# A change to a kernel

A Trainium2 kernel in Tile. Each change is traced through the code before it is run; then its result is given, and at the end why.

## The inputs

The reference program's inputs, by name, type and shape:

~~~text
x: float32 [4, 256, 56, 56]
L0_conv_w1: float32 [32, 256]
L0_conv_b1: float32 [32]
L0_conv_w2: float32 [32, 256]
L0_conv_b2: float32 [32]
L0_conv_w3: float32 [256, 256]
L0_conv_b3: float32 [256]
L0_conv_wp: float32 [2, 2]
L0_conv_bp: float32 [2]
L0_conv_bn1_g: float32 [34]
L0_conv_bn1_b: float32 [34]
L0_conv_bn1_m: float32 [34]
L0_conv_bn1_v: float32 [34]
L0_conv_cw1: float32 [32, 34]
L0_conv_bn2_g: float32 [32]
L0_conv_bn2_b: float32 [32]
L0_conv_bn2_m: float32 [32]
L0_conv_bn2_v: float32 [32]
L0_conv_cw2: float32 [32, 32]
L0_conv_cb2: float32 [32]
L1_attn_qkv_w: float32 [768, 256]
L1_attn_qkv_b: float32 [768]
L1_attn_proj_w: float32 [256, 256]
L1_attn_proj_b: float32 [256]
L1_ffn_attention_mask: float32 [8, 1, 1, 4096]
L1_ffn_wr: float32 [256, 1]
L1_ffn_br: float32 [1]
L1_ffn_w1: float32 [256, 1024]
L1_ffn_b1: float32 [1024]
L1_ffn_w2: float32 [1024, 256]
L1_ffn_b2: float32 [256]
~~~

## The kernel

This version passes the check below. Parts that the changes do not touch are left out, as marked.

~~~python
from contextlib import ExitStack
import concourse.bass as bass
import concourse.tile as tile
from concourse import mybir
from concourse._compat import with_exitstack
F32 = mybir.dt.float32
BF16 = mybir.dt.bfloat16
F32R = mybir.dt.float32r
AF = mybir.ActivationFunctionType
ALU = mybir.AluOpType
AX = mybir.AxisListType
PSUM = bass.MemoryType.PSUM
DRAM = bass.MemoryType.DRAM
P = 128
NB = 4
C = 256
H = W = 56
HW = H * W
KS = 7
PAD = 3
KK = KS * KS
WP = W + 2 * PAD
REL = 32
SH = 8
BN_EPS = GN_EPS = 1e-5
LN_EPS = 1e-5
NH = 8
DH = 32
SCALE = DH**-0.5
CSHIFT = 5.0
FF = 4 * C
TOPK = int(0.5 * HW) - 1
# ... lines 33 to 42 stand in the diff
COL = {name: i for i, name in enumerate(COLS)}
def view(t, offset, dims):
    return bass.AP(t.tensor, t.offset + offset, [list(t.ap[0])] + [list(d) for d in dims])
def bn_affine(nc, pool, par, n, eps, tag):
    s = pool.tile([n, 1], F32, tag=f"{tag}s", name=f"{tag}s")
    nc.scalar.activation(s, par[:, 3:4], AF.Sqrt, bias=eps)
    nc.vector.reciprocal(s, s)
    nc.vector.tensor_tensor(s, s, par[:, 0:1], ALU.mult)
    t = pool.tile([n, 1], F32, tag=f"{tag}t", name=f"{tag}t")
# ... lines 52 to 315 stand in the diff
        nc.tensor.matmul(p[:, 0, :n], mean_w, src[:, c], start=c == 0, stop=c == 1)
    xc = pool.tile([P, 2, width], F32, tag="ln_xc", name=f"ln_xc_{at}")
    nc.vector.tensor_tensor(
        xc[:, :, :n], src, p[:, 0:1, :n].to_broadcast([P, 2, n]), ALU.subtract
    )
    nc.scalar.activation(dst, xc[:, :, :n], AF.Square)
    for c in range(2):
        nc.tensor.matmul(p[:, 1, :n], mean_w, dst[:, c], start=c == 0, stop=c == 1)
    rs = pool.tile([P, 1, width], F32, tag="ln_rs", name=f"ln_rs_{at}")
    nc.scalar.activation(rs[:, 0, :n], p[:, 1, :n], AF.Sqrt, bias=eps)
    nc.vector.reciprocal(rs[:, 0, :n], rs[:, 0, :n])
# ... lines 327 to 335 stand in the diff
    const = ctx.enter_context(tc.tile_pool(name="attn_const", bufs=1))
    tp = ctx.enter_context(tc.tile_pool(name="t", bufs=1))
    lnp = ctx.enter_context(tc.tile_pool(name="attn_ln", bufs=3))
    kp = ctx.enter_context(tc.tile_pool(name="kphi", bufs=2))
    qp = ctx.enter_context(tc.tile_pool(name="q", bufs=1))
    smp = ctx.enter_context(tc.tile_pool(name="attn_small", bufs=2))
    sqp = ctx.enter_context(tc.tile_pool(name="sq", bufs=3))
    outp = ctx.enter_context(tc.tile_pool(name="attn_out", bufs=2))
    mm = ctx.enter_context(tc.tile_pool(name="attn_mm", bufs=1, space=PSUM))
    ftp = ctx.enter_context(tc.tile_pool(name="attn_ft", bufs=2, space=PSUM))
    accp = ctx.enter_context(tc.tile_pool(name="attn_acc", bufs=1, space=PSUM))
    HR = DH // 2
    par = const.tile([P, len(COLS)], F32, name="apar")
    nc.sync.dma_start(par, d["par"])
    col = lambda name: par[:, COL[name] : COL[name] + 1]
    ident = const.tile([P, P], F32, name="aident")
    nc.sync.dma_start(ident, d["ident"])
    wkv = const.tile([P, 2, 2, 2 * P], F32, name="wkv")
    nc.sync.dma_start(wkv, d["kv_wT"].rearrange("(c p) g o -> p c g o", p=P))
    wq = const.tile([P, 2, C], F32, name="wq")
    nc.sync.dma_start(wq, d["q_wT"].rearrange("(c p) o -> p c o", p=P))
    wo = const.tile([P, 2, C], F32, name="wo")
    nc.sync.dma_start(wo, d["proj_wT"].rearrange("(c p) o -> p c o", p=P))
    kvb = const.tile([P, 2, 2, P], F32, name="kvb")
    nc.sync.dma_start(kvb, d["kv_b"].to_broadcast([P, 2, 2, P]))
    nc.vector.tensor_scalar(kvb[:, :, 0], kvb[:, :, 0], SCALE, None, ALU.mult)
    eps = const.tile([P, 1], F32, name="aeps")
    nc.vector.memset(eps, LN_EPS)
# ... lines 364 to 368 left out
    with tc.tile_pool(name="attn_load", bufs=1) as lp:
        for i, (dst, name, n) in enumerate(
            ((psel, "pair_sum", 8), (psel16, "pair_sum16", 2), (hbc, "head_bc", 4))
        ):
            x = lp.tile([P, n, P], F32, name=f"al{i}")
            nc.sync.dma_start(x, d[name].rearrange("n p o -> p n o"))
            nc.vector.tensor_copy(dst, x)
    bd = [[const.tile([P, P], F32, name=f"bd{i}_{g}") for i in range(3)] for g in range(2)]
# ... lines 377 to 382 left out
    for b in range(NB):
        xn = tp.tile([P, 2, HW], F32, tag="xn", name=f"xn{b}")
        for m in range(NT):
            mn = min(P, HW - m * P)
            f = slice(m * P, m * P + mn)
            at = f"{b}_{m}"
            if m % 4 == 0:
                n = min(4 * P, HW - m * P)
                t = lnp.tile([P, 2, 4 * P], F32, tag="t", name=f"t_{at}", bufs=2)
                nc.sync.dma_start(
                    t[:, :, :n], xs[b, :, m * P : m * P + n].rearrange("(c p) f -> p c f", p=P)
                )
            p = mm.tile([P, 2, P], F32, tag="mm", name=f"tt_{at}")
            for c in range(2):
                nc.tensor.transpose(p[:mn, c], t[:, c, m % 4 * P : m % 4 * P + mn], ident)
            st = lnp.tile([P, 6], F32, tag="st", name=f"st_{at}")
            nc.vector.bn_stats(st[:mn], p[:mn].rearrange("p c f -> p (c f)"))
            mv = lnp.tile([P, 2], F32, tag="mv", name=f"mv_{at}")
            nc.vector.bn_aggr(mv[:mn], st[:mn])
            rs = lnp.tile([P, 1], F32, tag="rs", name=f"rs_{at}")
            nc.scalar.activation(rs[:mn], mv[:mn, 1:2], AF.Sqrt, bias=eps[:mn])
            nc.vector.reciprocal(rs[:mn], rs[:mn])
            xt = lnp.tile([P, 2, P], F32, tag="xt", name=f"xt_{at}")
            nc.vector.tensor_scalar(
                xt[:mn], p[:mn], mv[:mn, 0:1], rs[:mn], ALU.subtract, ALU.mult
            )
            p = mm.tile([P, 2, P], F32, tag="mm", name=f"tx_{at}")
            for c in range(2):
                nc.tensor.transpose(p[:, c, :mn], xt[:mn, c], ident[:mn, :mn])
            nc.scalar.activation(xn[:, :, f], p[:, :, :mn], AF.Copy)
        oT = tp.tile([P, 2, HW], F32, tag="oT", name=f"oT{b}")
        for g in range(2):
            bg = f"{b}_{g}"
            acc = accp.tile([P, 2, 512], F32, tag="T", name=f"T_{bg}")
            GO = 512 - DH - 1
            for m in range(NT):
                mn = min(P, HW - m * P)
                f = slice(m * P, m * P + mn)
                at = f"{bg}_{m}"
                p = mm.tile([P, 2, P], F32, tag="mm", name=f"kv_{at}")
                for c in range(2):
                    nc.tensor.matmul(
                        p[:mn].rearrange("p c f -> p (c f)"), xn[:, c, f], wkv[:, c, g],
# ... lines 426 to 430 left out
                nc.vector.scalar_tensor_tensor(
                    phi[:mn, :, :DH], p[:mn, 0].rearrange("p (h i) -> p h i", i=DH), SCALE,
                    kvb[:mn, g, 0].rearrange("p (h i) -> p h i", i=DH), ALU.mult, ALU.add,
                )
                nc.vector.tensor_tensor(v[:mn], p[:mn, 1], kvb[:mn, g, 1], ALU.add)
                nc.gpsimd.tensor_copy(phi[:mn, :, K0 : K0 + DH], phi[:mn, :, :DH])
                for eng, h0, h1 in ((nc.vector, 0, 3), (nc.gpsimd, 3, 4)):
                    e = phi[:mn, h0:h1]
                    eng.tensor_tensor(
                        view(e, KR, [[NF, h1 - h0], [DH, 17], [1, DH]]),
                        view(e, 0, [[NF, h1 - h0], [0, 17], [1, DH]]),
                        view(e, 0, [[NF, h1 - h0], [1, 17], [1, DH]]),
                        ALU.mult,
                    )
                for i, (o, n) in enumerate(((K0, NA), (K0 + NA, NBF))):
                    for h in range(4):
                        r = slice(h * DH, (h + 1) * DH)
                        nc.tensor.matmul(
                            acc[r, i, :n], v[:mn, r], phi[:mn, h, o : o + n],
                            start=m == 0, stop=i == 1 and m == NT - 1,
                        )
                for h in range(4):
                    r = slice(h * DH, (h + 1) * DH)
                    nc.tensor.matmul(
                        acc[r, 0, GO:], phi[:mn, h, :DH], phi[:mn, h, K0 : K0 + DH + 1],
                        start=False, stop=m == NT - 1,
                    )
            lo = smp.tile([P, 2 * DH], F32, tag="lo", name=f"lo_{bg}")
# ... lines 459 to 495 left out
            p = mm.tile([P, 4, P], F32, tag="mm", name=f"tm_{bg}")
# ... lines 497 to 500 left out
            p = mm.tile([P, P], F32, tag="mm", name=f"tl_{bg}")
# ... lines 502 to 512 left out
                p = mm.tile([P, CH], F32, tag="mm", name=f"pq_{at}")
# ... lines 514 to 525 left out
                p = mm.tile([P, CH], F32, tag="mm", name=f"py_{at}")
# ... lines 527 to 568 left out
            ahead = squares(*steps[0])
            for i_step, (q, j) in enumerate(steps):
# ... lines 571 to 573 left out
                if i_step + 1 < len(steps):
                    ahead = squares(*steps[i_step + 1])
# ... lines 576 to 586 left out
                pr = mm.tile([P, CH], F32, tag="mm", name=f"pr_{at}")
# ... lines 588 to 603 left out
                p = mm.tile([P, CH], F32, tag="mm", name=f"po_{b}_{q}_{c}")
# ... lines 605 to 614 left out
def ffn_layer(ctx: ExitStack, tc: tile.TileContext, d, ts: bass.AP, out: bass.AP):
    nc = tc.nc
    const = ctx.enter_context(tc.tile_pool(name="ffn_const", bufs=1))
    tp = ctx.enter_context(tc.tile_pool(name="ft", bufs=2))
    up = ctx.enter_context(tc.tile_pool(name="u", bufs=2))
    rp = ctx.enter_context(tc.tile_pool(name="rank", bufs=2))
    lnp = ctx.enter_context(tc.tile_pool(name="ffn_ln", bufs=2))
    hp = ctx.enter_context(tc.tile_pool(name="h", bufs=2))
    cp = ctx.enter_context(tc.tile_pool(name="cmp", bufs=4))
    mm = ctx.enter_context(tc.tile_pool(name="ffn_mm", bufs=2, space=PSUM))
    ps1 = ctx.enter_context(tc.tile_pool(name="ffn_ps1", bufs=2, space=PSUM))
    ps2 = ctx.enter_context(tc.tile_pool(name="ffn_ps2", bufs=1, space=PSUM))
    par = const.tile([P, len(COLS)], F32, name="fpar")
    nc.sync.dma_start(par, d["par"])
    col = lambda name: par[:, COL[name] : COL[name] + 1]
    w1 = const.tile([P, 2, FF], F32, name="fw1")
    nc.sync.dma_start(w1, d["ffn_w1"].rearrange("(c p) o -> p c o", p=P))
    w2 = const.tile([P, FF // P, C], F32, name="fw2")
    nc.sync.dma_start(w2, d["ffn_w2"].rearrange("(c p) o -> p c o", p=P))
    ident = const.tile([P, P], F32, name="fident")
    nc.sync.dma_start(ident, d["ident"])
# ... lines 636 to 638 left out
    nc.vector.memset(mean_w, 1.0 / C)
    eps = const.tile([P, 1], F32, name="feps")
    nc.vector.memset(eps, LN_EPS)
# ... lines 642 to 644 left out
    for c in range(2):
        nc.vector.tensor_copy(wr[:, c], col(f"wr_{c}").to_broadcast([P, P]))
    full = HW // P
    for b in range(NB):
        t = tp.tile([P, 2, HW], F32, tag="t", name=f"ft{b}")
        u = up.tile([P, 2, HW], F32, tag="u", name=f"u{b}")
        wrow = rp.tile([P, HW], F32, tag="wrow", name=f"wrow{b}")
        for q in range(NCH):
            f = slice(q * CH, (q + 1) * CH)
            nc.sync.dma_start(t[:, :, f], ts[b, :, f].rearrange("(c p) f -> p c f", p=P))
        for q in range(NCH):
            f = slice(q * CH, (q + 1) * CH)
            at = f"f{b}_{q}"
            layer_norm(nc, mm, lnp, mean_w, eps, t[:, :, f], u[:, :, f], CH, CH, at)
# ... lines 659 to 661 left out
            nc.scalar.activation(wrow[:, f], p[:, :CH], AF.Identity, bias=col("br"))
            nc.gpsimd.tensor_tensor(t[:, :, f], t[:, :, f], u[:, :, f], ALU.add)
        wcol = rp.tile([P, NT], F32, tag="wcol", name=f"wcol{b}")
        for m in range(0, full, 8):
            e = min(full, m + 8)
            diag = rp.tile([P, 8, P], F32, tag="diag", name=f"diag{b}_{m}", bufs=1)
            nc.vector.tensor_tensor(
                diag[:, : e - m], wrow[:, m * P : e * P].rearrange("p (t f) -> p t f", f=P),
                ident.unsqueeze(1).to_broadcast([P, e - m, P]), ALU.mult,
            )
            nc.vector.tensor_reduce(wcol[:, m:e], diag[:, : e - m], AX.X, ALU.add)
        if full < NT:
            n = HW - full * P
            last = rp.tile([P, 8, P], F32, tag="diag", name=f"last{b}", bufs=1)
            nc.vector.tensor_tensor(
                last[:n, 0, :n], wrow[:n, full * P :], ident[:n, :n], ALU.mult
            )
            nc.vector.tensor_reduce(wcol[:n, full:], last[:n, 0, :n], AX.X, ALU.add)
        for q in range(NCH):
            f0, f1 = q * CH, (q + 1) * CH
            at = f"{b}_{q}"
            pr = ps1.tile([P, 512], F32, tag="ps1", name=f"pr_{at}")
            for m in range(NT):
                m0 = m * P
                mn = min(P, HW - m0)
                before = cp.tile([P, CH], BF16, tag="cmp", name=f"cmp_{at}_{m}")
# ... lines 688 to 697 left out
                if a < z:
                    eq = cp.tile([P, P], BF16, tag="eq", name=f"eq_{at}_{m}")
                    nc.vector.scalar_tensor_tensor(
                        eq[:mn, : z - a], wrow[:mn, a:z], wj, later[:mn, a - m0 : z - m0],
                        ALU.is_le, ALU.mult,
# ... lines 703 to 707 left out
                nc.tensor.matmul(
                    pr[:, :CH], ones[:mn], before[:mn], start=m == 0, stop=m == NT - 1
                )
            mw = cp.tile([P, CH], F32, tag="mw", name=f"mw_{at}", bufs=2)
            nc.vector.scalar_tensor_tensor(
                mw, pr[:, :CH], float(TOPK), wrow[:, f0:f1], ALU.is_lt, ALU.mult
            )
            h = hp.tile([P, FF // P, CH], F32, tag="h", name=f"h_{at}")
            for k in range(0, FF // P, 2):
                p = mm.tile([P, 2, 512], F32, tag="mm", name=f"ph_{at}_{k}")
                for i in range(2):
                    for c in range(2):
                        nc.tensor.matmul(
                            p[:, i, :CH], w1[:, c, (k + i) * P : (k + i + 1) * P],
                            u[:, c, f0:f1], start=c == 0, stop=c == 1,
                        )
                    nc.scalar.activation(
                        h[:, k + i], p[:, i, :CH], AF.Gelu_apprx_tanh, bias=col(f"fb1_{k + i}")
# ... lines 726 to 728 left out
            for c in range(2):
                for k in range(FF // P):
                    nc.tensor.matmul(
                        p[:, c, :CH], w2[:, k, c * P : (c + 1) * P], h[:, k],
                        start=k == 0, stop=k == FF // P - 1,
                    )
                nc.vector.scalar_tensor_tensor(
                    y[:, c], p[:, c, :CH], col(f"fb2_{c}"), mw, ALU.add, ALU.mult
                )
            nc.vector.tensor_tensor(y, y, t[:, :, f0:f1], ALU.add)
            nc.sync.dma_start(out[b, :, f0:f1].rearrange("(c p) f -> p c f", p=P), y)
def tile_hybrid(tc: tile.TileContext, d, out: bass.AP):
    with tc.tile_pool(name="scratch", bufs=1, space=DRAM) as dram:
        xs = dram.tile([NB, C, HW], F32, name="xs")
        ts = dram.tile([NB, C, HW], F32, name="ts")
        conv_layer(tc, d, xs)
        attn_layer(tc, d, xs, ts)
        ffn_layer(tc, d, ts, out)
def layouts(inputs):
    import numpy as np
    f = lambda k: np.asarray(inputs[k])
    c = lambda k: f(f"L0_conv_{k}")
    rep = lambda a: np.tile(a, NB)
    cols = {}
# ... lines 753 to 763 stand in the diff
    halves("fb1", f("L1_ffn_b1"), 8)
    halves("fb2", f("L1_ffn_b2"))
    cols["br"] = np.tile(f("L1_ffn_br"), P)
    halves("wr", f("L1_ffn_wr")[:, 0])
    def diag(w):
        out = np.zeros((P, P), np.float32)
        for n in range(NB):
            out[n * REL : (n + 1) * REL, n * REL : (n + 1) * REL] = w.T
        return out
# ... lines 773 to 778 stand in the diff
    head_sum = (i[:, None] // DH == np.arange(DH)[None, :] // (DH // 4)).astype(np.float32)
    head_bc = np.stack(
        [(i[:, None] == DH * q + 8 * (i[None, :] // DH)).astype(np.float32) for q in range(4)]
    )
    def pair_sums():
        s = np.zeros((2, 4, 2, 2, DH, 4, DH), np.float32)
        for e in range(2):
            for r in range(DH // 2):
                for a in range(DH):
                    s[e, r // 4, :, e, a, r % 4, a] = 1
                    s[e, r // 4, :, e, (a + r) % DH, r % 4, a] = 1
        return s.reshape(8, P, P)
    def pair_sums16():
        s = np.zeros((2, 2, 2, DH, 2, 2, DH), np.float32)
        for t in range(2):
            for e in range(2):
                for a in range(DH):
                    s[t, :, e, a, t, e, a] = 1
                    s[t, :, e, (a + DH // 2) % DH, t, e, a] = 1
        return s.reshape(2, P, P)
    g = np.arange(P) // (C // 32)
    cw1 = c("cw1")
    return {
        "x": f("x").reshape(NB, C, HW),
        "par": np.stack([cols[k] for k in COLS], axis=1),
        "par_pos": np.repeat(
            np.stack([c(f"bn1_{k}")[REL:] for k in "gbmv"], axis=1), KK, axis=0
        ),
        "ident": np.eye(P, dtype=np.float32),
        "gavg": (g[:, None] == g[None, :]).astype(np.float32) / np.float32(C // 32),
        "later": (np.arange(P)[None, :] > np.arange(P)[:, None]).astype(np.float32),
        "loc": np.stack(
            [
                np.broadcast_to(reflected(W)[None, :], (WP, WP)),
                np.broadcast_to(reflected(H)[:, None], (WP, WP)),
            ]
# ... lines 815 to 825 stand in the diff
        "q_wT": f("L1_attn_qkv_w")[:C].T,
        "pair_sum": pair_sums(),
        "pair_sum16": pair_sums16(),
        "head_sum": head_sum,
        "head_bc": head_bc,
        "proj_wT": f("L1_attn_proj_w").T,
        "ffn_w1": f("L1_ffn_w1"),
        "ffn_w2": f("L1_ffn_w2"),
    }
def kernel(**inputs):
    import numpy as np
    import concourse.bacc as bacc
    from concourse.bass_utils import run_bass_kernel_spmd
    nc = bacc.Bacc("TRN2", target_bir_lowering=False, num_devices=1)
    arrays, d = {}, {}
    for name, a in layouts(inputs).items():
        a = np.ascontiguousarray(a)
        arrays[f"in_{name}"] = a
        d[name] = nc.dram_tensor(
            f"in_{name}", a.shape, mybir.dt.from_np(a.dtype), kind="ExternalInput"
        ).ap()
    out = nc.dram_tensor("out", (NB, C, HW), F32, kind="ExternalOutput").ap()
# ... lines 848 to 850 left out
    return r.results[0]["out"].reshape(NB, C, H, W)
~~~

## The check

Each version is built for the chip and then run in the instruction-level simulator with its race detector on. The run must end, and the outputs must be finite and agree with the reference within bounds. A version can fail by a data race, a semaphore race, a deadlock, NaN or inf, wrong values, a read of memory that it has not written, or a refusal by the build. The simulator fills memory that was never written with NaN and refuses most reads of bytes that still belong to an earlier tile. Tile gives a tile its slot at its first write; tiles of one tag take their slots in the order in which the code first writes them, while other ready work may be reordered; a deadlock over slots is found when the kernel is built.

## Change 1, to the kernel above

~~~diff
--- before.py
+++ after.py
@@ -33,10 +33,14 @@
 CH = 8 * W
 NCH = HW // CH
 NT = (HW + P - 1) // P
+UR = 4
+UF = UR * W
+NU = H // UR
+NR = 2 * KS
 COLS = (
     [f"bn1_{k}" for k in "gbmv"]
     + [f"bn2_{k}" for k in "gbmv"]
-    + ["b1", "b2", "cb2", "b3_0", "b3_1", "q_0", "q_1", "k_0", "k_1", "pb_0", "pb_1"]
+    + ["b12", "cb2", "b3_0", "b3_1", "q_0", "q_1", "k_0", "k_1", "pb_0", "pb_1"]
     + [f"fb1_{i}" for i in range(8)]
     + ["fb2_0", "fb2_1", "br", "wr_0", "wr_1"]
 )
@@ -52,264 +56,330 @@
     nc.vector.tensor_tensor(t, s, par[:, 2:3], ALU.mult)
     nc.vector.tensor_tensor(t, par[:, 1:2], t, ALU.subtract)
     return s, t
+def split(nc, h, l, x):
+    nc.vector.tensor_copy(h, x)
+    nc.gpsimd.tensor_tensor(l, x, h.bitcast(F32), ALU.subtract)
 @with_exitstack
 def conv_layer(ctx: ExitStack, tc: tile.TileContext, d, xs: bass.AP):
     nc = tc.nc
     x = d["x"]
     const = ctx.enter_context(tc.tile_pool(name="conv_const", bufs=1))
     dram = ctx.enter_context(tc.tile_pool(name="conv_dram", bufs=1, space=DRAM))
-    x3d = dram.tile([P, SH, H, WP], F32, name="x3d")
+    RW = SH * WP
+    x3d = [dram.tile([WP, REL, RW], F32, name=f"x3d{n}") for n in range(NB)]
+    a1d = [dram.tile([REL, HW], F32, name=f"a1d{n}") for n in range(NB)]
+    a2d = [dram.tile([REL, WP * WP + PAD], F32, name=f"a2d{n}") for n in range(NB)]
     ppd = dram.tile([2, WP, WP], F32, name="ppd")
-    posd = dram.tile([2, KK, HW], F32, name="posd")
+    phl = dram.tile([2, 2, KS, KS, HW], F32, name="phl")
+    posd = dram.tile([NU, REL, NR, UF], F32, name="posd")
     par = const.tile([P, len(COLS)], F32, name="par")
     nc.sync.dma_start(par, d["par"])
     pposs = const.tile([2 * KK, 4], F32, name="pposs")
     nc.scalar.dma_start(pposs, d["par_pos"])
-    ident = const.tile([P, P], F32, name="ident")
-    nc.scalar.dma_start(ident, d["ident"])
     gavg = const.tile([P, P], F32, name="gavg")
     nc.scalar.dma_start(gavg, d["gavg"])
-    w12 = const.tile([P, 2, 2, REL], F32, name="w12")
-    nc.scalar.dma_start(w12[:, 0], d["w1T"].rearrange("(c p) o -> p c o", p=P))
-    nc.scalar.dma_start(w12[:, 1], d["w2T"].rearrange("(c p) o -> p c o", p=P))
+    w12 = const.tile([P, 2, 2 * REL], F32, name="w12")
+    nc.scalar.dma_start(w12, d["w12T"].rearrange("(c p) o -> p c o", p=P))
     w3 = const.tile([P, 2, C], F32, name="w3")
     nc.scalar.dma_start(w3, d["w3T"].rearrange("(c p) o -> p c o", p=P))
     cw1 = const.tile([P, P], F32, name="cw1")
     nc.scalar.dma_start(cw1, d["cw1_diag"])
-    cw1p = const.tile([2, P], F32, name="cw1p")
-    nc.scalar.dma_start(cw1p, d["cw1_pos"])
     cw2 = const.tile([P, P], F32, name="cw2")
     nc.scalar.dma_start(cw2, d["cw2_diag"])
+    stk = const.tile([P, 2, REL], F32, name="stk")
+    nc.scalar.dma_start(stk, d["stack"])
     eps = const.tile([P, 1], F32, name="eps")
     nc.vector.memset(eps, GN_EPS)
+    cw1p = const.tile([P, P], F32R, name="cw1p")
     col = lambda name: par[:, COL[name] : COL[name] + 1]
-    a1 = const.tile([P, HW], F32, name="a1")
-    a2 = const.tile([P, WP, WP], F32, name="a2")
+    s1, t1 = bn_affine(nc, const, par[:, 0:4], P, eps, "bn1")
+    s2, t2 = bn_affine(nc, const, par[:, 4:8], P, eps, "bn2")
+    sh = const.tile([P, 1], F32, name="sh")
+    nc.vector.tensor_tensor(sh, s1, col("b12"), ALU.mult)
+    nc.vector.tensor_tensor(sh[:REL], sh[:REL], t1[:REL], ALU.add)
     with ExitStack() as pre:
-        xp = pre.enter_context(tc.tile_pool(name="x", bufs=NB))
-        sp = pre.enter_context(tc.tile_pool(name="pre_small", bufs=2))
-        stp = pre.enter_context(tc.tile_pool(name="stag", bufs=2))
-        ps = pre.enter_context(tc.tile_pool(name="pre_psum", bufs=4, space=PSUM))
-        pss = pre.enter_context(tc.tile_pool(name="pre_psum_small", bufs=2, space=PSUM))
-        xn = []
-        for n in range(NB):
-            t = xp.tile([P, 2, HW], F32, tag="x", name=f"x{n}")
-            for c in range(2):
-                eng = nc.sync if c == 0 else nc.scalar
-                eng.dma_start(t[:, c], x[n, c * P : (c + 1) * P])
-            xn.append(t)
-        s1, t1 = bn_affine(nc, const, par[:, 0:4], P, eps, "bn1")
-        s2, t2 = bn_affine(nc, const, par[:, 4:8], P, eps, "bn2")
-        sh1 = const.tile([P, 1], F32, name="sh1")
-        nc.vector.tensor_scalar(sh1, s1, col("b1"), t1, ALU.mult, ALU.add)
-        sh2 = const.tile([P, 1], F32, name="sh2")
-        nc.vector.tensor_scalar(sh2, s1, col("b2"), None, ALU.mult)
-        with tc.tile_pool(name="pos", bufs=1) as pp:
-            wp = pp.tile([2, 2], F32, name="wp")
-            nc.sync.dma_start(wp, d["wpT"])
-            bp = pp.tile([2, 1], F32, name="bp")
-            nc.sync.dma_start(bp, d["bp"])
-            ppf = ppd.rearrange("j h w -> j (h w)")
-            for i in range(0, WP * WP, CH):
-                n = min(CH, WP * WP - i)
-                loc = pp.tile([2, CH], F32, tag="loc", name=f"loc{i}", bufs=3)
-                nc.sync.dma_start(loc[:, :n], d["loc"][:, i : i + n])
-                pst = pss.tile([P, CH], F32, tag="small", name=f"pst{i}")
-                nc.tensor.matmul(pst[:2, :n], wp, loc[:, :n], start=True, stop=True)
-                pt = pp.tile([2, CH], F32, tag="pt", name=f"pt{i}", bufs=3)
-                nc.scalar.activation(pt[:, :n], pst[:2, :n], AF.Identity, bias=bp)
-                nc.sync.dma_start(ppf[:, i : i + n], pt[:, :n])
-            cen = pp.tile([2 * KK, H, W], F32, name="cen")
-            shf = pp.tile([2 * KK, H, W], F32, name="shf")
+        pp = pre.enter_context(tc.tile_pool(name="pos", bufs=1))
+        pss = pre.enter_context(tc.tile_pool(name="pos_psum", bufs=2, space=PSUM))
+        wp = pp.tile([2, 2], F32, name="wp")
+        nc.sync.dma_start(wp, d["wpT"])
+        bp = pp.tile([2, 1], F32, name="bp")
+        nc.sync.dma_start(bp, d["bp"])
+        wpos = pp.tile([P, P], F32, name="wpos")
+        nc.sync.dma_start(wpos, d["cw1_pos"])
+        part = pp.tile([P, 2], F32, name="part")
+        nc.sync.dma_start(part, d["part"])
+        wh = pp.tile([P, P], F32R, name="wh")
+        wl = pp.tile([P, P], F32R, name="wl")
+        split(nc, wh, wl, wpos)
+        wt = pp.tile([P, P], F32, name="wt")
+        nc.vector.tensor_scalar(wt, wh.bitcast(F32), part[:, 0:1], None, ALU.mult)
+        nc.vector.scalar_tensor_tensor(
+            cw1p, wl.bitcast(F32), part[:, 1:2], wt, ALU.mult, ALU.add
+        )
+        ppf = ppd.rearrange("j h w -> j (h w)")
+        for i in range(0, WP * WP, CH):
+            n = min(CH, WP * WP - i)
+            loc = pp.tile([2, CH], F32, tag="loc", name=f"loc{i}", bufs=3)
+            nc.sync.dma_start(loc[:, :n], d["loc"][:, i : i + n])
+            pst = pss.tile([P, CH], F32, tag="small", name=f"pst{i}")
+            nc.tensor.matmul(pst[:2, :n], wp, loc[:, :n], start=True, stop=True)
+            pt = pp.tile([2, CH], F32, tag="pt", name=f"pt{i}", bufs=3)
+            nc.scalar.activation(pt[:, :n], pst[:2, :n], AF.Identity, bias=bp)
+            nc.sync.dma_start(ppf[:, i : i + n], pt[:, :n])
+        cen = pp.tile([2 * KK, H, W], F32, name="cen")
+        shf = pp.tile([2 * KK, H, W], F32, name="shf")
+        for j in range(2):
+            nc.sync.dma_start(
+                cen[j * KK : (j + 1) * KK],
+                ppd[j, PAD : PAD + H, PAD : PAD + W].unsqueeze(0).to_broadcast([KK, H, W]),
+            )
+            for ki in range(KS):
+                src = ppd[j, ki : ki + H, 0:W]
+                r = j * KK + ki * KS
+                nc.scalar.dma_start(
+                    shf[r : r + KS],
+                    bass.AP(src.tensor, src.offset, [[1, KS], [WP, H], [1, W]]),
+                )
+        sp1, tp1 = bn_affine(nc, const, pposs, 2 * KK, eps[: 2 * KK], "bnp")
+        nc.vector.tensor_tensor(cen, cen, shf, ALU.subtract)
+        nc.scalar.activation(cen, cen, AF.Relu, bias=tp1, scale=sp1)
+        ph = pp.tile([2 * KK, HW], F32R, name="ph")
+        pl = pp.tile([2 * KK, HW], F32R, name="pl")
+        split(nc, ph, pl, cen.rearrange("p h w -> p (h w)"))
+        for i, t in enumerate((ph, pl)):
+            nc.sync.dma_start(phl[i].rearrange("j a b f -> (j a b) f"), t.bitcast(F32))
+        for g in range(4):
             for j in range(2):
-                nc.sync.dma_start(
-                    cen[j * KK : (j + 1) * KK],
-                    ppd[j, PAD : PAD + H, PAD : PAD + W].unsqueeze(0).to_broadcast([KK, H, W]),
-                )
-                for ki in range(KS):
-                    src = ppd[j, ki : ki + H, 0:W]
-                    r = j * KK + ki * KS
-                    nc.scalar.dma_start(
-                        shf[r : r + KS],
-                        bass.AP(src.tensor, src.offset, [[1, KS], [WP, H], [1, W]]),
-                    )
-            sp1, tp1 = bn_affine(nc, const, pposs, 2 * KK, eps[: 2 * KK], "bnp")
-            nc.vector.tensor_tensor(cen, cen, shf, ALU.subtract)
-            nc.scalar.activation(cen, cen, AF.Relu, bias=tp1, scale=sp1)
-            nc.sync.dma_start(
-                posd.rearrange("j k f -> (j k) f"), cen.rearrange("p h w -> p (h w)")
-            )
-        for n in range(NB):
-            mv = sp.tile([P, 2, 2], F32, tag="mv", name=f"mv{n}")
-            for c in range(2):
-                st = sp.tile([P, NCH, 6], F32, tag="st", name=f"st{n}_{c}")
-                for q in range(NCH):
-                    nc.vector.bn_stats(st[:, q], xn[n][:, c, q * CH : (q + 1) * CH])
-                nc.vector.bn_aggr(mv[:, c], st.rearrange("p q s -> p (q s)"))
-            pm = pss.tile([P, CH], F32, tag="small", name=f"pm{n}")
-            nc.tensor.matmul(pm[:, 0:2], gavg, mv[:, :, 0], start=True, stop=True)
-            gm = sp.tile([P, 2], F32, tag="gm", name=f"gm{n}")
-            nc.vector.tensor_copy(gm, pm[:, 0:2])
-            dv = sp.tile([P, 2], F32, tag="dv", name=f"dv{n}")
-            nc.vector.tensor_tensor(dv, mv[:, :, 0], gm, ALU.subtract)
-            nc.vector.tensor_tensor(dv, dv, dv, ALU.mult)
-            nc.vector.tensor_tensor(dv, dv, mv[:, :, 1], ALU.add)
-            pv = pss.tile([P, CH], F32, tag="small", name=f"pv{n}")
-            nc.tensor.matmul(pv[:, 0:2], gavg, dv, start=True, stop=True)
-            rs = sp.tile([P, 2], F32, tag="rs", name=f"rs{n}")
-            nc.scalar.activation(rs, pv[:, 0:2], AF.Sqrt, bias=eps)
-            nc.vector.reciprocal(rs, rs)
-            for c in range(2):
-                nc.vector.tensor_scalar(
-                    xn[n][:, c], xn[n][:, c], gm[:, c : c + 1], rs[:, c : c + 1],
-                    ALU.subtract, ALU.mult,
-                )
-        for q in range(NCH):
-            f = slice(q * CH, (q + 1) * CH)
-            for i in range(2):
-                pt = ps.tile([P, 512], F32, tag="ps", name=f"px{i}_{q}")
-                for n in range(NB):
-                    for c in range(2):
-                        nc.tensor.matmul(
-                            pt[n * REL : (n + 1) * REL, :CH], w12[:, i, c], xn[n][:, c, f],
-                            start=c == 0, stop=c == 1,
+                for t in range(4):
+                    for half in range(2):
+                        eng = nc.sync if half else nc.scalar
+                        eng.dma_start(
+                            posd[:, g * 8 + j * 4 + t, half * KS : (half + 1) * KS]
+                            .rearrange("u r f -> r u f"),
+                            phl[t % 2, j, :, 3 * half + g].rearrange("r (u f) -> r u f", f=UF),
                         )
-                if i == 0:
-                    nc.scalar.activation(a1[:, f], pt[:, :CH], AF.Identity, bias=sh1, scale=s1)
-                else:
-                    nc.scalar.activation(
-                        a2[:, PAD + 8 * q : PAD + 8 * q + 8, PAD : PAD + W],
-                        pt[:, :CH].rearrange("p (h w) -> p h w", w=W),
-                        AF.Identity, bias=sh2, scale=s1,
-                    )
-            stag = stp.tile([P, NB * 2, 8, WP], F32, tag="stag", name=f"stag{q}")
-            for n in range(NB):
-                for g in range(2):
-                    pt = ps.tile([P, 512], F32, tag="ps", name=f"p3_{q}_{n}_{g}")
-                    for c in range(2):
-                        nc.tensor.matmul(
-                            pt[:, :CH], w3[:, c, g * P : (g + 1) * P], xn[n][:, c, f],
-                            start=c == 0, stop=c == 1,
-                        )
-                    nc.vector.tensor_scalar(
-                        stag[:, n * 2 + g, :, PAD : PAD + W],
-                        pt[:, :CH].rearrange("p (h w) -> p h w", w=W),
-                        col(f"b3_{g}"), None, ALU.add,
-                    )
-            rows = stag.rearrange("p a h w -> p (a h) w")
-            for i in range(PAD):
-                for to, of in ((i, 2 * PAD - i), (WP - 1 - i, WP - 1 - 2 * PAD + i)):
-                    nc.gpsimd.tensor_copy(rows[:, :, to : to + 1], rows[:, :, of : of + 1])
-            for n in range(NB):
-                for g in range(2):
-                    nc.sync.dma_start(
-                        x3d[n * REL : (n + 1) * REL, 4 * g : 4 * g + 4, 8 * q : 8 * q + 8]
-                        .rearrange("l s h w -> s l (h w)"),
-                        stag[:, n * 2 + g].rearrange("p h w -> p (h w)"),
-                    )
-        for i in range(PAD):
-            for to, of in ((i, 2 * PAD - i), (WP - 1 - i, WP - 1 - 2 * PAD + i)):
-                nc.gpsimd.tensor_copy(
-                    a2[:, PAD : PAD + H, to : to + 1], a2[:, PAD : PAD + H, of : of + 1]
-                )
-        for i in range(PAD):
-            for to, of in ((i, 2 * PAD - i), (WP - 1 - i, WP - 1 - 2 * PAD + i)):
-                nc.gpsimd.tensor_copy(a2[:, to], a2[:, of])
-    RB = 4
-    RS = 2
-    FS = RS * W
-    KF = KS * FS
-    x_nat = x.rearrange("n (l s) f -> (n l) s f", s=SH)
-    xs_nat = xs.rearrange("n (l s) f -> (n l) s f", s=SH)
-    x3p = ctx.enter_context(tc.tile_pool(name="x3", bufs=2))
-    xrp = ctx.enter_context(tc.tile_pool(name="xr", bufs=2))
+    xp = ctx.enter_context(tc.tile_pool(name="x", bufs=1))
+    sp = ctx.enter_context(tc.tile_pool(name="pre_small", bufs=2))
+    stp = ctx.enter_context(tc.tile_pool(name="stag", bufs=2))
+    winp = ctx.enter_context(tc.tile_pool(name="window", bufs=2))
+    yp = ctx.enter_context(tc.tile_pool(name="y", bufs=2))
     lp = ctx.enter_context(tc.tile_pool(name="logits", bufs=2))
-    yp = ctx.enter_context(tc.tile_pool(name="y", bufs=2))
-    prp = ctx.enter_context(tc.tile_pool(name="prod", bufs=4))
+    prp = ctx.enter_context(tc.tile_pool(name="prod", bufs=3))
     smp = ctx.enter_context(tc.tile_pool(name="soft", bufs=2))
     mm = ctx.enter_context(tc.tile_pool(name="mm", bufs=2, space=PSUM))
     accp = ctx.enter_context(tc.tile_pool(name="acc", bufs=2, space=PSUM))
-    for b in range(H // RB):
-        r0 = b * RB
-        x3 = x3p.tile([P, SH, RB + 2 * PAD, WP], F32, tag="x3", name=f"x3_{b}")
-        lo, hi = max(r0 - PAD, 0), min(r0 + RB + PAD, H)
-        nc.sync.dma_start(x3[:, :, lo - r0 + PAD : hi - r0 + PAD], x3d[:, :, lo:hi])
-        for r in [*range(r0 - PAD, 0), *range(H, r0 + RB + PAD)]:
-            of = -r if r < 0 else 2 * (H - 1) - r
-            nc.sync.dma_start(x3[:, :, r - r0 + PAD], x3d[:, :, of])
-        xr = xrp.tile([P, SH, RB * W], F32, tag="xr", name=f"xr_{b}")
-        nc.sync.dma_start(xr, x_nat[:, :, r0 * W : (r0 + RB) * W])
-        for s in range(RB // RS):
-            rr = r0 + s * RS
-            at = f"{b}_{s}"
-            lg = lp.tile([P, KK, FS], F32, tag="lg", name=f"lg_{at}")
-            lgf = lg.rearrange("p k f -> p (k f)")
-            pos = lp.tile([2, KK, FS], F32, tag="pos", name=f"pos_{at}")
-            nc.sync.dma_start(pos, posd[:, :, rr * W : rr * W + FS])
-            posf = pos.rearrange("j k f -> j (k f)")
+    def edges(rows):
+        for i in range(PAD):
+            for to, of in ((i, 2 * PAD - i), (WP - 1 - i, WP - 1 - 2 * PAD + i)):
+                nc.gpsimd.tensor_copy(rows[..., to : to + 1], rows[..., of : of + 1])
+    def padded_rows(q):
+        yield PAD + 8 * q, 0, 8
+        if q == 0:
+            for i in range(PAD):
+                yield i, PAD - i, 1
+        if q == NCH - 1:
+            for i in range(PAD):
+                yield WP - 1 - i, 7 - PAD + i, 1
+    def prelude(n):
+        xn = xp.tile([P, 2, HW], F32, tag="x", name=f"x{n}")
+        for c in range(2):
+            eng = nc.sync if c == 0 else nc.scalar
+            eng.dma_start(xn[:, c], x[n, c * P : (c + 1) * P])
+        mv = sp.tile([P, 2, 2], F32, tag="mv", name=f"mv{n}")
+        for c in range(2):
+            st = sp.tile([P, NCH, 6], F32, tag="st", name=f"st{n}_{c}")
+            for q in range(NCH):
+                nc.vector.bn_stats(st[:, q], xn[:, c, q * CH : (q + 1) * CH])
+            nc.vector.bn_aggr(mv[:, c], st.rearrange("p q s -> p (q s)"))
+        pm = mm.tile([P, CH], F32, tag="p1", name=f"pm{n}")
+        nc.tensor.matmul(pm[:, 0:2], gavg, mv[:, :, 0], start=True, stop=True)
+        gm = sp.tile([P, 2], F32, tag="gm", name=f"gm{n}")
+        nc.vector.tensor_copy(gm, pm[:, 0:2])
+        dv = sp.tile([P, 2], F32, tag="dv", name=f"dv{n}")
+        nc.vector.tensor_tensor(dv, mv[:, :, 0], gm, ALU.subtract)
+        nc.vector.tensor_tensor(dv, dv, dv, ALU.mult)
+        nc.vector.tensor_tensor(dv, dv, mv[:, :, 1], ALU.add)
+        pv = mm.tile([P, CH], F32, tag="p1", name=f"pv{n}")
+        nc.tensor.matmul(pv[:, 0:2], gavg, dv, start=True, stop=True)
+        rs = sp.tile([P, 2], F32, tag="rs", name=f"rs{n}")
+        nc.scalar.activation(rs, pv[:, 0:2], AF.Sqrt, bias=eps)
+        nc.vector.reciprocal(rs, rs)
+        for c in range(2):
+            nc.vector.tensor_scalar(
+                xn[:, c], xn[:, c], gm[:, c : c + 1], rs[:, c : c + 1],
+                ALU.subtract, ALU.mult,
+            )
+        for q in range(NCH):
+            f = slice(q * CH, (q + 1) * CH)
+            pt = mm.tile([P, CH], F32, tag="p1", name=f"px{n}_{q}")
+            for c in range(2):
+                nc.tensor.matmul(
+                    pt[: 2 * REL], w12[:, c], xn[:, c, f], start=c == 0, stop=c == 1
+                )
+            sa = stp.tile([2 * REL, 8, WP], F32, tag="sa", name=f"sa{n}_{q}")
+            nc.scalar.activation(
+                sa[:, :, PAD : PAD + W], pt[: 2 * REL].rearrange("p (h w) -> p h w", w=W),
+                AF.Identity, bias=sh[: 2 * REL], scale=s1[: 2 * REL],
+            )
+            edges(sa[REL:])
+            nc.sync.dma_start(
+                a1d[n][:, f].rearrange("l (h w) -> l h w", w=W), sa[:REL, :, PAD : PAD + W]
+            )
+            for to, of, k in padded_rows(q):
+                nc.sync.dma_start(
+                    a2d[n][:, to * WP : (to + k) * WP],
+                    sa[REL:, of : of + k].rearrange("l h w -> l (h w)"),
+                )
+            for g in range(2):
+                pt = mm.tile([P, CH], F32, tag="p2", name=f"p3_{n}_{q}_{g}")
+                for c in range(2):
+                    nc.tensor.matmul(
+                        pt, w3[:, c, g * P : (g + 1) * P], xn[:, c, f],
+                        start=c == 0, stop=c == 1,
+                    )
+                stag = stp.tile([P, 8, WP], F32, tag="stag", name=f"stag{n}_{q}_{g}")
+                nc.scalar.activation(
+                    stag[:, :, PAD : PAD + W], pt.rearrange("p (h w) -> p h w", w=W),
+                    AF.Identity, bias=col(f"b3_{g}"),
+                )
+                edges(stag)
+                for to, of, k in padded_rows(q):
+                    nc.sync.dma_start(
+                        x3d[n][to : to + k, g * REL // 2 : (g + 1) * REL // 2]
+                        .rearrange("r l (s w) -> (l s) r w", w=WP),
+                        stag[:, of : of + k],
+                    )
+    x_nat = x.rearrange("n (l s) f -> n l s f", s=SH)
+    xs_nat = xs.rearrange("n (l s) f -> n l s f", s=SH)
+    def shifted(src, offset, count):
+        return bass.AP(src.tensor, src.offset + offset, [[1, 4], [src.ap[0][0], REL], [1, count]])
+    def logits(n, u):
+        at = f"{n}_{u}"
+        f = slice(u * UF, (u + 1) * UF)
+        r0 = u * UR
+        a1 = winp.tile([P, UF], F32, tag="a1", name=f"a1_{at}")
+        nc.sync.dma_start(a1, a1d[n][:, f].unsqueeze(0).to_broadcast([4, REL, UF]))
+        na = (UR + KS - 1) * WP
+        a2 = winp.tile([P, na], F32, tag="a2", name=f"a2_{at}")
+        nc.sync.dma_start(a2, shifted(a2d[n], r0 * WP, na))
+        pos = winp.tile([P, 4 * UF], F32R, tag="pos", name=f"pos_{at}")
+        src = posd[u]
+        nc.scalar.dma_start(
+            pos[:96].bitcast(F32),
+            bass.AP(src.tensor, src.offset, [[4 * UF, 3], [NR * UF, REL], [1, 4 * UF]]),
+        )
+        nc.scalar.dma_start(
+            pos[96:, : 2 * UF].bitcast(F32),
+            bass.AP(src.tensor, src.offset + 12 * UF, [[NR * UF, REL], [1, 2 * UF]]),
+        )
+        y1 = yp.tile([P, NR, UF], F32, tag="y1", name=f"y1_{at}")
+        for half in range(2):
+            h7 = slice(half * KS, (half + 1) * KS)
+            nc.vector.tensor_tensor(
+                y1[:, h7].rearrange("p k (h w) -> p k h w", w=W),
+                view(a1, 0, [[0, KS], [W, UR], [1, W]]),
+                view(a2, 3 * half, [[WP, KS], [WP, UR], [1, W]]),
+                ALU.subtract,
+            )
+            nc.scalar.activation(y1[:, h7], y1[:, h7], AF.Relu)
+        lg = lp.tile([P, NR, UF], F32, tag="lg", name=f"lg_{at}")
+        y1f, lgf = y1.rearrange("p k f -> p (k f)"), lg.rearrange("p k f -> p (k f)")
+        def first(i):
+            c = slice(i * CH, (i + 1) * CH)
+            p1 = mm.tile([P, CH], F32, tag="p1", name=f"p1_{at}_{i}")
+            nc.tensor.matmul(p1, cw1, y1f[:, c], start=True, stop=False)
+            r = slice(i // 2 * REL, (i // 2 + 1) * REL)
+            o = i % 2 * CH
+            nc.tensor.matmul(p1, cw1p[r], pos[r, o : o + CH], start=False, stop=True)
+            y2 = yp.tile([P, CH], F32, tag="y2", name=f"y2_{at}_{i}")
+            nc.scalar.activation(y2, p1, AF.Relu, bias=t2, scale=s2)
+            return y2
+        n2 = NR * UF // CH
+        ahead = first(0)
+        for i in range(n2):
+            y2, ahead = ahead, first(i + 1) if i + 1 < n2 else None
+            p2 = mm.tile([P, CH], F32, tag="p2", name=f"p2_{at}_{i}")
+            nc.tensor.matmul(p2, cw2, y2, start=True, stop=True)
+            nc.scalar.activation(
+                lgf[:, i * CH : (i + 1) * CH], p2, AF.Identity, bias=col("cb2")
+            )
+        mx = smp.tile([P, UF], F32, tag="mx", name=f"mx_{at}")
+        nc.vector.tensor_reduce(mx, lg.rearrange("p k f -> p f k"), AX.X, ALU.max)
+        mxd = dram.tile([REL, 4, UF], F32, tag="mxd", name=f"mxd_{at}", bufs=3)
+        nc.sync.dma_start(mxd.rearrange("l g f -> g l f"), mx)
+        mg = smp.tile([P, 4, UF], F32, tag="mg", name=f"mg_{at}")
+        nc.sync.dma_start(mg, mxd.unsqueeze(0).to_broadcast([4, REL, 4, UF]))
+        return lg, mg
+    def sums(n, u, lg, mg):
+        at = f"{n}_{u}"
+        r0 = u * UR
+        nx = UR + KS - 1
+        x3 = winp.tile([P, nx, RW], F32, tag="x3", name=f"x3_{at}")
+        for g in range(4):
+            nc.sync.dma_start(
+                x3[g * REL : (g + 1) * REL, :, : RW - g],
+                x3d[n][r0 : r0 + nx, :, g:].rearrange("r l f -> l r f"),
+            )
+        xr = smp.tile([P, SH, W], F32, tag="xr", name=f"xr_{at}")
+        for c in range(UR):
+            nc.scalar.dma_start(
+                xr[c * REL : (c + 1) * REL], x_nat[n, :, :, (r0 + c) * W : (r0 + c + 1) * W]
+            )
+        m = smp.tile([P, UF], F32, tag="m", name=f"m_{at}")
+        nc.vector.tensor_reduce(m, mg.rearrange("p g f -> p f g"), AX.X, ALU.max)
+        nc.vector.tensor_tensor(lg, lg, view(m, 0, [[0, NR], [1, UF]]), ALU.subtract)
+        lgf = lg.rearrange("p k f -> p (k f)")
+        nc.scalar.activation(lgf, lgf, AF.Exp)
+        rs = accp.tile([P, UF], F32, tag="rs", name=f"rs_{at}", bufs=1)
+        for r in range(NR):
+            j = r % 4
+            nc.tensor.matmul(
+                rs[j * REL : (j + 1) * REL], stk[:, r // KS], lg[:, r],
+                start=r < 4, stop=r + 4 >= NR,
+            )
+        rp = smp.tile([P, UF], F32, tag="rp", name=f"rp_{at}")
+        nc.scalar.activation(rp, rs, AF.Copy)
+        acc = accp.tile([P, 512], F32, tag="acc", name=f"acc_{at}", bufs=1)
+        for half in range(2):
             for ki in range(KS):
-                y1 = yp.tile([P, KF], F32, tag="y1", name=f"y1_{at}_{ki}")
+                r = half * KS + ki
+                pr = prp.tile([P, UR, SH, W], F32, tag="pr", name=f"pr_{at}_{r}")
                 nc.vector.tensor_tensor(
-                    y1.rearrange("p (k h w) -> p k h w", k=KS, h=RS),
-                    view(a1, rr * W, [[0, KS], [W, RS], [1, W]]),
-                    view(a2, (rr + ki) * WP, [[1, KS], [WP, RS], [1, W]]),
-                    ALU.subtract,
-                )
-                nc.scalar.activation(y1, y1, AF.Relu)
-                p1 = mm.tile([P, 2, 512], F32, tag="mm", name=f"p1_{at}_{ki}")
-                hf = KF // 2
-                for i in range(2):
-                    f = slice(i * hf, (i + 1) * hf)
-                    nc.tensor.matmul(p1[:, i, :hf], cw1, y1[:, f], start=True, stop=False)
-                    fp = slice(ki * KF + i * hf, ki * KF + (i + 1) * hf)
-                    nc.tensor.matmul(p1[:, i, :hf], cw1p, posf[:, fp], start=False, stop=True)
-                y2 = yp.tile([P, KF], F32, tag="y2", name=f"y2_{at}_{ki}")
-                nc.scalar.activation(
-                    y2.rearrange("p (i f) -> p i f", i=2), p1[:, :, :hf], AF.Relu,
-                    bias=t2, scale=s2,
-                )
-                p2 = mm.tile([P, 2, 512], F32, tag="mm", name=f"p2_{at}_{ki}")
-                for i in range(2):
+                    pr,
+                    view(x3, ki * RW + 3 * half, [[RW, UR], [WP, SH], [1, W]]),
+                    view(lg, r * UF, [[W, UR], [0, SH], [1, W]]),
+                    ALU.mult,
+                )
+                for c in range(UR):
                     nc.tensor.matmul(
-                        p2[:, i, :hf], cw2, y2[:, i * hf : (i + 1) * hf], start=True, stop=True
-                    )
-                nc.scalar.activation(
-                    lgf[:, ki * KF : (ki + 1) * KF].rearrange("p (i f) -> p i f", i=2),
-                    p2[:, :, :hf], AF.Identity, bias=col("cb2"),
-                )
-            mx = smp.tile([P, FS], F32, tag="mx", name=f"mx_{at}")
-            nc.vector.tensor_reduce(mx, lg.rearrange("p k f -> p f k"), AX.X, ALU.max)
-            nc.vector.tensor_tensor(lg, lg, view(mx, 0, [[0, KK], [1, FS]]), ALU.subtract)
-            nc.scalar.activation(lgf, lgf, AF.Exp)
-            rz = smp.tile([P, FS], F32, tag="rz", name=f"rz_{at}")
-            nc.vector.tensor_reduce(rz, lg.rearrange("p k f -> p f k"), AX.X, ALU.add)
-            nc.vector.reciprocal(rz, rz)
-            acc = accp.tile([P, 2, 512], F32, tag="acc", name=f"acc_{at}")
-            for k in range(KK):
-                ki, kj = divmod(k, KS)
-                pr = prp.tile([P, SH * FS], F32, tag="pr", name=f"pr_{at}_{k}")
-                nc.vector.tensor_tensor(
-                    pr.rearrange("p (s h w) -> p s h w", s=SH, h=RS),
-                    x3[:, :, s * RS + ki : s * RS + ki + RS, kj : kj + W],
-                    view(lg, k * FS, [[0, SH], [W, RS], [1, W]]),
-                    ALU.mult,
-                )
-                for g in range(2):
-                    nc.tensor.matmul(
-                        acc[:, g, : 4 * FS], ident, pr[:, g * 4 * FS : (g + 1) * 4 * FS],
-                        start=k == 0, stop=k == KK - 1,
-                    )
-            at_s = slice(s * FS, (s + 1) * FS)
-            o = smp.tile([P, SH, FS], F32, tag="o", name=f"o_{at}")
-            for g in range(2):
-                nc.vector.tensor_tensor(
-                    o[:, 4 * g : 4 * g + 4],
-                    acc[:, g, : 4 * FS].rearrange("p (s f) -> p s f", s=4),
-                    view(rz, 0, [[0, 4], [1, FS]]),
-                    ALU.mult,
-                )
-            nc.gpsimd.tensor_tensor(xr[:, :, at_s], xr[:, :, at_s], o, ALU.add)
-        nc.scalar.dma_start(xs_nat[:, :, r0 * W : (r0 + RB) * W], xr)
+                        acc[c * REL : (c + 1) * REL, : SH * W], stk[:, half],
+                        pr[:, c].rearrange("p s w -> p (s w)"),
+                        start=r == 0, stop=r == NR - 1,
+                    )
+        rz = accp.tile([P, UF], F32, tag="rs", name=f"rz_{at}", bufs=1)
+        for c in range(UR):
+            nc.tensor.matmul(
+                rz[c * REL : (c + 1) * REL, :W], stk[:, 0], rp[:, c * W : (c + 1) * W],
+                start=True, stop=True,
+            )
+        rc = smp.tile([P, W], F32, tag="rc", name=f"rc_{at}")
+        nc.vector.reciprocal(rc, rz[:, :W])
+        o = smp.tile([P, SH, W], F32, tag="o", name=f"o_{at}")
+        nc.vector.tensor_tensor(
+            o, acc[:, : SH * W].rearrange("p (s w) -> p s w", w=W), view(rc, 0, [[0, SH], [1, W]]),
+            ALU.mult,
+        )
+        nc.gpsimd.tensor_tensor(o, o, xr, ALU.add)
+        for c in range(UR):
+            nc.scalar.dma_start(
+                xs_nat[n, :, :, (r0 + c) * W : (r0 + c + 1) * W], o[c * REL : (c + 1) * REL]
+            )
+    for n in range(NB):
+        prelude(n)
+        ahead = logits(n, 0)
+        for u in range(NU):
+            now, ahead = ahead, logits(n, u + 1) if u + 1 < NU else None
+            sums(n, u, *now)
 def layer_norm(nc, ps, pool, mean_w, eps, src, dst, n, width, at):
     p = ps.tile([P, 2, 512], F32, tag="mm", name=f"ln_p_{at}")
     for c in range(2):
@@ -327,9 +397,6 @@
     nc.vector.tensor_tensor(
         dst, xc[:, :, :n], rs[:, :, :n].to_broadcast([P, 2, n]), ALU.mult
     )
-def split(nc, h, l, x):
-    nc.vector.tensor_copy(h, x)
-    nc.gpsimd.tensor_tensor(l, x, h.bitcast(F32), ALU.subtract)
 @with_exitstack
 def attn_layer(ctx: ExitStack, tc: tile.TileContext, d, xs: bass.AP, ts: bass.AP):
     nc = tc.nc
@@ -753,11 +820,12 @@
     for k in "gbmv":
         cols[f"bn1_{k}"] = rep(c(f"bn1_{k}")[:REL])
         cols[f"bn2_{k}"] = rep(c(f"bn2_{k}"))
-    cols["b1"], cols["b2"], cols["cb2"] = rep(c("b1")), rep(c("b2")), rep(c("cb2"))
+    cols["b12"] = np.tile(np.concatenate([c("b1"), c("b2")]), 2)
+    cols["cb2"] = rep(c("cb2"))
     def halves(name, a, n=2):
         for i in range(n):
             cols[f"{name}_{i}"] = a[i * P : (i + 1) * P]
-    halves("b3", c("b3").reshape(REL, SH).T.reshape(-1))
+    halves("b3", c("b3"))
     halves("q", f("L1_attn_qkv_b")[:C])
     halves("k", f("L1_attn_qkv_b")[C : 2 * C])
     halves("pb", f("L1_attn_proj_b"))
@@ -773,6 +841,11 @@
     def reflected(n):
         lin = np.linspace(-1.0, 1.0, n, dtype=np.float32)
         return np.pad(lin, PAD, mode="reflect")
+    cw1_pos = np.zeros((4, 2, 4, 4, REL), np.float32)
+    for n in range(4):
+        cw1_pos[n, :, :, n] = c("cw1")[:, REL:].T[:, None]
+    stack = np.stack([np.stack([np.eye(REL, dtype=np.float32)] * 4)] * 2, axis=2)
+    stack[0, :, 1] = 0
     kvb = f("L1_attn_qkv_b")[C:].reshape(2, 2, P)
     kvw = f("L1_attn_qkv_w")[C:].reshape(2, 2, P, C)
     i = np.arange(P)
@@ -815,11 +888,12 @@
         ).reshape(2, WP * WP),
         "wpT": c("wp").T,
         "bp": c("bp")[:, None],
-        "w1T": c("w1").T,
-        "w2T": c("w2").T,
-        "w3T": c("w3").reshape(REL, SH, C).transpose(1, 0, 2).reshape(C, C).T,
+        "w12T": np.concatenate([c("w1"), c("w2")]).T,
+        "w3T": c("w3").T,
         "cw1_diag": diag(cw1[:, :REL]),
-        "cw1_pos": np.tile(cw1[:, REL:].T, (1, NB)),
+        "cw1_pos": np.tile(cw1_pos.reshape(REL, P), (4, 1)),
+        "part": np.stack([i // 2 % 2 == 0, i // 2 % 2 == 1], axis=1).astype(np.float32),
+        "stack": stack.reshape(P, 2, REL),
         "cw2_diag": diag(c("cw2")),
         "kv_b": np.stack([kvb[s, g] for g in range(2) for s in (0, 1)]).reshape(1, 2, 2, P),
         "kv_wT": kvw.transpose(3, 1, 0, 2).reshape(C, 2, 2 * P),
~~~

### Trace

**Step 1. The hunks in order.**
- Constants: UR=4, UF=224, NU=14, NR=14. COLS merges `b1`,`b2` into `b12`.
- `split` moves above `conv_layer`, with its body unchanged.
- DRAM: per-image `x3d`, `a1d`, `a2d`; `phl`; a new `posd`; `mxd`.
- Constants in SBUF: `w12` [P,2,64], `stk`, `cw1p` in F32R, `sh`.
- The position prelude gains weight and feature splits and re-layout DMAs.
- `prelude(n)` handles one image, with PSUM tags p1 and p2 and SBUF tags sa and stag.
- `logits` and `sums` replace the block loop. Partitions now mean (column shift g, l), and later (row c, l).
- `layouts` gains `w12T`, natural `w3T`, `cw1_pos`, `part`, `stack`, natural `b3`.

**Step 2. Host arrays.** `cw1_pos[n, :, :, n]` has shape (2,4,32) and receives (2,1,32). Row n*8+j*4+t, column n*32+o holds the weight. `part` uses `i // 2 % 2`, which is t//2, so t=0,1 take wh and t=2,3 take wl. `phl[t % 2, ...]` gives high, low, high, low. The four products hh, hl, lh, ll follow. `b12` has 64 entries tiled twice, so 128. `stack` becomes (4,32,2,32), and `stack[0, :, 1] = 0` clears shift 0 in half 1. Halves cover kj 0..3 and 3..6, so exactly the duplicate kj=3 is removed.

**Step 3. Affine.** `sh = s1*b12`, then `t1` is added on `[:REL]` only. Rows 0..31 give s1*a1+s1*b1+t1, and rows 32..63 give s1*a2+s1*b2. Their difference matches the old `sh1` and `sh2`. All slices start at partition 0.

**Step 4. Padding.** For q=0, rows 0,1,2 come from local rows 3,2,1. For q=6, row 61 comes from local 4 (interior 52), row 60 from 5, row 59 from 6. The old code used `WP - 1 - 2 * PAD + i`=55, interior 52: equal. The main pieces fill rows 3..58. `edges` fills columns before the DMAs read them, on GpSimd at partitions 32..63 and 0..127. The a1 rows skip edges and export only PAD:PAD+W, which the activation wrote. Ellipsis indexing is new here, and no printed line proves or disproves it.

**Step 5. x3d.** Destination `(l s) r w` has strides l=496 and s=62; 8*62=496, so it merges to 128 rows. Natural channel g*128+p maps to l=g*16+p//8, s=p%8, which agrees with `g * REL // 2`. Load for shift g copies RW-g values starting at g. Highest column read in `sums` is 3+7*62+55=492. For g=3 the written range is 0..492, so the read fits exactly. Rows ki+c reach 6+3=9, with nx=10. At u=13, r0=52 and rows 52..61 exist.

**Step 6. a2d.** Its row holds 3844+3=3847 values. At u=0, shift 3 reads 3..622. At u=6, r0=24, start 1488+3. At u=13 it reads 3224+3..3846, the last cell of the row: in bounds. Are those cells written? `padded_rows` covers rows 0..61, cells 0..3843. Cells 3844..3846 have no writer. So at u=13, shifts 1..3 copy unwritten padding into `a2` positions 619, 618..619, 617..619. Does any compute read them? The view's highest position is 3+6*62+3*62+55=616. No, it stops before 617. The DMA does transport never-written DRAM bytes. Whether a transport of NaN bytes that nothing consumes counts as a refused read is not settled by any printed line, and the Trainium skill does not say. This remains the sharpest risk.

**Step 7. Position features.** `posd` index is g*8+j*4+t over rows ki of each half. Loop g,j,t,half writes all 32*14 rows for each of 14 u. The load places rows 0..3, 4..7, 8..11 on partition blocks 0..2 and rows 12,13 on block 3, `: 2 * UF`. CH=448=2*UF. First trip i=0: block 0, columns 0..447. Middle i=3: block 1, columns 448..895, rows 6,7. Last i=6: block 3, columns 0..447, rows 12,13. All were written, and lhsT and rhs start at one partition.

Is F32R legal? `cw1p` is written as F32R by VectorE. `pos` gets bits by DMA from `ph`/`pl`, both written as F32R; bitcasts keep the DMA from being a cast, which the DMA page of the Trainium skill allows only from GpSimd. A build check on the DMA's F32 view is conceivable but not shown.

**Step 8. Row tiles in one bank.** p1 gets a 128-row fp32 matmul and then a 32-row one. The PSUM page of the Trainium skill warns of different row tiles of one tiling mode writing one bank at once. The full-row matmul occupies every row group, including the second's, and the skill has MATMULs starting and completing in program order. Adjacent `first` calls use the other p1 slot, with p2 work in another bank. No concurrent pair is found within one bank.

**Step 9. Maxima and sums.** `mx` goes to `mxd` as g l f, returns as [4,32,4,224] onto 128 partitions, and `m` reduces over g. Each l gets one common maximum.
`rs`: r=0..3 start on quadrants 0..3; r=4..9 accumulate; stops at 10,11,12,13 for quadrants 2,3,0,1. Each quadrant has its own start, and starts clear only the quadrants written.
`rp` then holds four partial sums; `rz[c]` adds them through `stk[:, 0]`, the full identity. Only `:W` is written, and only `rz[:, :W]` is read.
`acc` row blocks c receive 448 columns over 14 products, with start at r=0 and stop at r=13. `o` joins xr with the same c,l layout.

**Step 10. Slots.** tag rs with bufs=1: `rz` first writes after `rp` has read `rs`, and `rp` needs nothing from `rz`. y2 with two bufs: y2_{i+2} is requested after p2_i has been issued. lg and mg: logits(u+1) takes the second slot while u is held; logits(u+2) comes after sums(u). x with bufs=1: prelude(n+1) follows all use of image n. No cycle appears.

**Step 11. Space.** PSUM: p1 2, p2 2, rs 1, acc 1 = 6 banks; the position pool is closed. SBUF in KB: x 25, stag 8, window 54, y 29, lg 25, pr 21.5, soft 20, constants about 5, near 188 against about 208.

**Step 12. Engines.** Each VectorE op takes at most one PSUM input: `acc` with `rc`. GpSimd touches only SBUF. Shapes such as [128,..] against [4,32,..] in DMAs also occur in the removed `x3d` store, and element counts agree.

**Step 13. Weighing.** Arithmetic, layouts, slots and banks close. Remaining risks are the unwritten tail of `a2d`, the F32R bits through DMA, and the ellipsis. The riskiest new access is `shifted(a2d[n], r0 * WP, na)` at u=13; `view(a2, 3 * half, [[WP, KS], [WP, UR], [1, W]])` ends at 616 and keeps the tail out of all arithmetic. The forecast is a pass, with a refused read as the leading alternative.

Verdict before the run: it passes the check (chance of passing: 58 in 100).

### Result

The version produced NaN or inf.

~~~text
NonfiniteError: a2d0_72 has 192 nan elements, 0.24193548387096775%
~~~

## Trying a fix

Step 6 found this: cells 3844..3846 of each `a2d` row have no writer. The message's 192 NaN elements are 32 rows times 1+2+3 tail copies at u=13 in `a2d0`; its percentage makes the whole 79360 = 128*620, the `a2` load. Loading only 617 positions suffices.

~~~diff
--- before.py
+++ after.py
@@ -260,5 +260,5 @@
         a1 = winp.tile([P, UF], F32, tag="a1", name=f"a1_{at}")
         nc.sync.dma_start(a1, a1d[n][:, f].unsqueeze(0).to_broadcast([4, REL, UF]))
-        na = (UR + KS - 1) * WP
+        na = (UR + KS - 1) * WP - PAD
         a2 = winp.tile([P, na], F32, tag="a2", name=f"a2_{at}")
         nc.sync.dma_start(a2, shifted(a2d[n], r0 * WP, na))
~~~

With `na` at 617, shift 3 at u=13 reads cells 3227..3843, and 3843 is the last one written. The compute view ends at 616, the last loaded position, so nothing it needs is lost. Tile `a2` only shrinks, so no space is added. The other partial loads, `x3` and `pos`, cover what is read. A race or wrong value that the stop hid remains possible; a pass is more likely. Chance of passing: 84 in 100.

The patched version passed the check.

The run confirms the repair under the check: the load now ends on written cells. The patched version was not run on a chip. It cures the unwritten read rather than hiding it, adds no ordering and gives up no overlap and no part of the change. The `+ PAD` in the allocation of `a2d` is now unused and could go. The pass does not test that removal. The numbers of the try agree with the printed lines.

## Why change 1 failed

The deciding rule is that a DMA is a reader of its source. The check's description gives NaN in memory never written, and the message shows that a DMA's source is inspected, whether or not arithmetic uses the values.

Before the change `a2` stayed in SBUF, its border filled by copies, and its view ended at cell 3843.

By the code, a chip would only copy dead columns that no arithmetic reads.

The trace in hindsight. Step 6 found the place and the numbers needed, then left open "Whether a transport of NaN bytes that nothing consumes counts as a refused read". Its question "Does any compute read them?" looked only at arithmetic. The printed description of the check settles it: the check fails a read of memory that the version has not written, and the DMA is itself such a reader.

Step 13 rightly said that the 616 bound of the view keeps the tail out of all arithmetic, but that bound protects values and not the load. It named a refused read as the leading alternative, where the reported form was NaN.

Step 5 had the contrast in hand: the `x3d` load is cut to `RW - g` and stays inside written cells, while the `a2d` load had no such cut. The F32R and ellipsis risks of step 13 are not borne out: the patched version keeps both and passes.

To carry over. When a DRAM scratch row is padded so that shifted loads stay in bounds, check at the last trip that every pad cell the load reaches has a writer, or cut the load to end on written cells; under this check a DMA that only carries unwritten cells already fails, even if no compute reads them.
